# A change to a kernel

A Trainium2 kernel in Tile for eight cores. Each change is traced through the code before it is run; then its result is given, and at the end why.

## The inputs

From the reference program:

~~~python
kernel_name = 'mk_conv_preact_d4_conv_nchw32_r4_824ed0'
~~~

The reference program's inputs, by name, type and shape, before any split over the cores:

~~~text
x: bfloat16 [16, 32, 64, 64]
L0_conv_weights_r: bfloat16 [4, 32, 32, 8, 16]
L0_conv_weights_i: bfloat16 [4, 32, 32, 8, 16]
L1_conv_gain: bfloat16 [1, 6]
L2_conv_weight: bfloat16 [32, 32, 5, 5]
L3_conv_weights: bfloat16 [32, 32, 64, 64]
~~~

## The kernel

This version passes the check below. Parts that the changes do not touch are left out, as marked.

~~~python
import numpy as np
import ml_dtypes
from concourse import mybir
from concourse.libnrt import PhysicalAddress, get_dma_mask_from_physical, logical_to_physical_core_id
BF = mybir.dt.bfloat16
FP = mybir.dt.float32
ALU = mybir.AluOpType
ACT = mybir.ActivationFunctionType
AX = mybir.AxisListType
GROUPS = [list(range(8))]
ALL = ("core_a", "core_b", "hbm")
def input_shard_spec():
# ... lines 13 to 18 left out
def make_consts():
    C, F = {}, {}
    n = np.arange(64)
    th = 2*np.pi*np.outer(n, n)/64
    cos, sin = np.cos(th), np.sin(th)
    e2 = np.eye(2)
    kxs = list(range(14)) + list(range(50, 64))
    def fwd(halves, extra, order, dc):
        blk = {"r": cos, "-r": -cos, "i": -sin, "-i": sin}
        cols = []
        for a in range(2):
            for k in zip(*halves):
                for kk in k:
                    cols += [blk[order[a][0]][kk], blk[order[a][1]][kk]]
        if extra is not None:
            for a in range(2):
                cols += [blk[order[a][0]][extra], blk[order[a][1]][extra]]
        m = np.array(cols).T
        w = m.shape[1] + (2 if dc else 0)
        out = np.zeros((2, 64, 2, w))
        for p in range(2):
            out[p, :, p, :m.shape[1]] = m
            if dc:
                out[p, :, p, -1] = 0.5
                out[1-p, :, p, -1] = -0.5
        return out.reshape(128, 2*w)
    xo = (("i", "r"), ("-r", "i"))
    C["f0"] = fwd((kxs[:14], kxs[14:]), None, xo, True)
    bd = lambda m: np.kron(e2, m)
    il = lambda m: np.kron(m, e2)
    ib = lambda m: np.einsum("ij,bc->ibcj", m, e2).reshape(2*m.shape[0], 2*m.shape[1])
    c16, s16 = cos[:16].T.copy(), sin[:16].T.copy()
    c16z = c16.copy(); c16z[:, 0] = 0
    C["c0"], C["s0"], C["c0z"] = bd(c16), bd(s16), bd(c16z)
    o16 = np.zeros((64, 16)); o16[:, 0] = 1
    C["on0"] = bd(o16)
    C["avg"] = np.full((128, 128), 1/8192)
    C["ident"] = np.eye(128)
    al = np.full((16, 1), 2.0); al[0] = 1
    es = lambda r, i: np.concatenate([il(r), il(i)], 1)
    C["e0r"] = es(al*cos[:16], al*sin[:16])
    C["e0i"] = es(-al*sin[:16], al*cos[:16])
    def fin(cr, ci):
        K = cr.shape[0]
# ... lines 63 to 67 left out
        return np.concatenate(list(out.reshape(4, 4*K, 128)), 1)
    C["g0"] = fin(cos[kxs]/4096, -sin[kxs]/4096)
    q = np.arange(8)
    F8 = [np.ones(8)/np.sqrt(8)]
    fr = [0]
    for k in (1, 2, 3):
        F8 += [np.cos(2*np.pi*k*q/8)/2, np.sin(2*np.pi*k*q/8)/2]
        fr += [k, k]
    F8 += [np.cos(np.pi*q)/np.sqrt(8)]
    fr = np.array(fr + [4])
    B8 = np.kron(np.eye(8), np.array(F8).T)
    C["b1"] = bd(B8)
    C["b2"] = il(B8)
    C["b3"] = il(B8.T)
    hp = lambda m: np.einsum("ij,pq->pijq", m, e2).reshape(128, 128)
    C["b4"] = hp(B8.T)
    C["idp"] = hp(np.eye(64))
# ... lines 85 to 90 left out
    C["sob"] = np.tile(np.concatenate([sm, df], 1)/32, (2, 1))
    C["dw"], C["sw"] = il(df), il(sm)
    C["pavg"] = il(np.kron(np.eye(8), np.ones((8, 8)))/64)
    C["bones"] = il(np.ones((64, 64))/64)
    C["wtm"] = np.repeat(np.kron(np.eye(8), np.ones((8, 1))), 2, 0)
    pad = np.zeros((64, 68))
    for j, s in enumerate([1] + list(range(64)) + [62, 61, 2]):
        pad[s, j] = 1
    C["pad"] = il(pad)
# ... lines 100 to 107 stand in the diff
    C["c3"], C["s3"], C["c3z"], C["c3n"], C["on3"] = ib(cos), ib(sin), ib(c64z), ib(-cos), ib(o64)
    C["e3r"] = es(cos, sin)
    C["e3i"] = es(-sin, cos)
    cr = 2*cos[:32].copy(); cr[0] = 1
    ci = -2*sin[:32]; ci[0] = cos[32]
    g3 = np.zeros((2, 4, 4, 32, 4, 16))
    for o in range(4):
        for i, m in enumerate((cr/4096, ci/4096)):
            g3[i, :, o, :, o] = m.reshape(32, 16, 4).transpose(2, 0, 1)
    C["g3"] = np.concatenate(list(g3.reshape(8, 128, 64)), 1)
    c = np.arange(128) % 32
    F["q"] = (c[:, None]//2 == c[None]//2)/8192.0
    P, NB = 8, 6
    ky = np.arange(P, dtype=np.float32); ky = np.minimum(ky, P-ky)
    kx = np.arange(P//2+1, dtype=np.float32)
    r = np.sqrt(ky[:, None]**2 + kx[None]**2)
    r = np.clip(r/np.float32(np.sqrt(2.0*(P//2)**2)+1e-08), 0, 1).astype(np.float32)
    cen = np.linspace(0, 1, NB).astype(np.float32)
    w = np.maximum(1 - np.abs(r[None]-cen[:, None, None])/np.float32(1/(NB-1)), 0)
    w = w/(w.sum(0, keepdims=True)+1e-8)
    hf = (r >= 0.6).astype(np.float32)
    wk = w[:, fr][:, :, fr]
    hk = hf[fr][:, fr]
    F["mw"] = np.repeat(np.tile(np.transpose(wk, (2, 0, 1)), (8, 1, 1)), 2, 0).reshape(128, 48)
    F["hf"] = np.repeat(np.tile(0.5*hk.T, (8, 1)), 2, 0)
    F["gm"] = (np.arange(128)[:, None] % 32 // 2 == np.arange(16)[None]) * 1.0
    C["ones"] = np.ones((128, 1))
# ... lines 135 to 140 stand in the diff
def kernel(tc, ins, outs):
    nc = tc.nc
    x, out = ins["x"], outs[0]
    C, F = make_consts()
    V, S, T, G = nc.vector, nc.scalar, nc.tensor, nc.gpsimd
    with tc.sbuf_pool(name="sb", bufs=1) as sb, \
         tc.psum_pool(name="ps", bufs=5) as pp, \
         tc.psum_pool(name="pk", bufs=3) as pk, \
         tc.manual_schedule(engines={mybir.EngineType.PE, mybir.EngineType.Activation, mybir.EngineType.DVE}):
        mm, tp = T.matmul, T.transpose
        pid = nc.partition_id()
        def ps():
            return pp.tile([128, 512], FP, name="ps", tag="ps")
        def psb():
            return pp.tile([128, 1024], BF, name="ps", tag="ps")
        def psk():
            return pk.tile([128, 512], FP, name="pk", tag="pk")
        turn = [0]
        def evac(o, i):
            turn[0] += 1
            if turn[0] % 2:
                V.tensor_copy(o, i)
            else:
# ... lines 164 to 173 stand in the diff
            for n in names:
                m = np.zeros((128, C[n].shape[1]), np.float32)
                m[:C[n].shape[0]] = C[n]
                mats.append(m)
            arr = np.concatenate(mats, 1).astype(ml_dtypes.bfloat16)
            d = nc.inline_tensor(arr, name="cst_" + tag)
            t = sb.tile([128, arr.shape[1]], BF, name="cs_" + tag)
            eng.dma_start(out=t[:], in_=d[:, :])
            o = 0
            for n in names:
# ... lines 184 to 197 stand in the diff
            wr = ins["L0_conv_weights_r"][bs].rearrange("b i o x y -> i b (o x y)")
            wi = ins["L0_conv_weights_i"][bs].rearrange("b i o x y -> i b (o x y)")
            for row, ver, w in ((0, 0, wi), (0, 1, wr), (1, 0, wr), (1, 1, wi)):
                lo = hf * 64 + row * 32
                nc.sync.dma_start(out=W0[lo:lo + 32, :, ver].rearrange("i b o z -> i b (o z)"), in_=w)
        Wk = sb.tile([128, 32, 2, 64], BF, name="Wk")
        wv = ins["L3_conv_weights"].rearrange("(a b) c h w -> a h b c w", a=2)
        for c in range(0, 32, 16):
            for a in range(2):
# ... lines 207 to 221 stand in the diff
        S.activation(wq[:], wu[:, 0:1], ACT.Sqrt)
        def busy(n):
            p = psk()
# ... lines 225 to 243 stand in the diff
        def kevac(o, i, eng):
            kturn[0] += 1
            if eng == "V" or (eng is None and kturn[0] % 2):
                V.tensor_copy(o, i)
            else:
                S.copy(o, i)
        YK = sb.tile([128, 2, 132, 32], BF, name="YK", tag="k17")
        def kgen():
            eng = yield
            for c in range(32):
                p = psk()
                mm(p[:, 0:264], lhsT=Wk[:, c].rearrange("p a w -> p (a w)"), rhs=K["fk"], start=True, stop=True)
                kevac(YK[:, :, :, c], p[:, 0:264].rearrange("p (a k) -> p a k", a=2), eng)
                eng = yield
            for kp in range(17):
                p = psk()
                m = 128 if kp < 16 else 64
# ... lines 261 to 271 stand in the diff
        kit = kgen()
        next(kit)
        def ksteps(n, eng=None):
            for _ in range(n):
                kit.send(eng)
        def a2a(dst, src):
            with tc.collective(replica_groups=GROUPS, shared_outs=[dst[:]], sems=1) as cc:
                (recv,) = cc.sems
                cc.remote_dma_broadcast_einops(dst[:], src[:], remote_sem=recv, rearrange="R p S f -> S p R f")
                cc.wait_inc(recv, 16, acquire=[dst[:]])
        def rstd(name, mean, e2, n, eps=1e-5):
            v = sb.tile([128, n], FP, name=name + "_v")
            V.tensor_tensor(v[:], mean, mean, ALU.mult)
            V.scalar_tensor_tensor(v[:], e2, eps, v[:], ALU.add, ALU.subtract)
            r = sb.tile([128, n], FP, name=name + "_r")
            S.activation(r[:], v[:], ACT.Sqrt)
# ... lines 288 to 300 stand in the diff
                for hb in range(16):
                    mm(p[:, 2 * k:2 * k + 2], lhsT=t[:, 4 * hb:4 * hb + 4].rearrange("p h c -> p (h c)"),
                             rhs=K["on2"], start=hb == 0, stop=hb == 15)
            s = sb.tile([128, 4], FP, name=name + "_s")
            V.tensor_copy(s[:], p[:, 0:4])
            p2 = ps()
            mm(p2[:, 0:4], lhsT=Q, rhs=s[:], start=True, stop=True)
            ms = sb.tile([128, 4], FP, name=name + "_ms")
            V.tensor_copy(ms[:], p2[:, 0:4])
            return ms
        def stats1(p, xt, sq, gs):
            for k, t in enumerate((xt, sq)):
                for g in gs:
                    mm(p[:, 16 * k + g:16 * k + g + 1], lhsT=t[:, g], rhs=K["ones"], start=True, stop=True)
        x0f = x0[:].rearrange("p g b w -> p g (b w)")
        busy(10)
        sq0 = sb.tile([128, 16, 128], BF, name="sq0", tag="sq")
        Y0 = sb.tile([128, 114, 32], BF, name="Y0", tag="Y")
        pst = ps()
        def fwd(Y, xt, f, w, gs, eng):
            for g in gs:
                p = ps()
                mm(p[:, 0:2 * w], lhsT=xt[:, g], rhs=f, start=True, stop=True)
                o, i = Y[:, :, 2 * g:2 * g + 2].rearrange("p k c -> p c k"), p[:, 0:2 * w].rearrange("p (c k) -> p c k", c=2)
                if eng[g] == "V":
                    V.tensor_copy(o, i)
                else:
                    S.copy(o, i)
# ... lines 329 to 331 left out
                mm(pst[:, k * 256:(k + 1) * 256].rearrange("p (g b w) -> p g b w", g=16, b=2), lhsT=K["avg"],
                   rhs=tv[:, :, :, 8 * a:8 * a + 8], start=a == 0, stop=a == 7)
        e0 = "SVSVSSVSVSVSVSVS"
        V.tensor_tensor(sq0[:, 0:8], x0f[:, 0:8], x0f[:, 0:8], ALU.mult)
        fwd(Y0, x0f, K["f0"], 114, range(0, 8), e0)
        V.tensor_tensor(sq0[:, 8:16], x0f[:, 8:16], x0f[:, 8:16], ALU.mult)
        stat_mm(0, x0f)
        stat_mm(1, sq0[:])
# ... lines 340 to 347 stand in the diff
        def lhs(Y, col, n):
            return Y[:, col:col + n].rearrange("p k c -> p (k c)")
        for kp in range(14):
            o = pv[:, kp]
            if kp == 0:
                mm(o[0:64], lhsT=lhs(Y0, 0, 2), rhs=K["c0z"], start=True, stop=False)
                mm(o[0:64], lhsT=lhs(Y0, 112, 2), rhs=K["on0"], start=False, stop=False)
                mm(o[0:64], lhsT=lhs(Y0, 56, 2), rhs=K["s0"], start=False, stop=True)
                mm(o[64:128], lhsT=lhs(Y0, 2, 2), rhs=K["c0"], start=True, stop=False)
                mm(o[64:128], lhsT=lhs(Y0, 58, 2), rhs=K["s0"], start=False, stop=True)
            else:
                mm(o, lhsT=lhs(Y0, 4 * kp, 4), rhs=K["c0"], start=True, stop=False)
                mm(o, lhsT=lhs(Y0, 56 + 4 * kp, 4), rhs=K["s0"], start=False, stop=True)
        for b in range(2):
            V.tensor_scalar(X0[:, :, b].rearrange("p s k y -> p k s y"),
                            pv[:, :, b].rearrange("p k (s y) -> p k s y", y=2), r0[:, b:b + 1], None, ALU.mult)
        X0r = sb.tile([128, 8, 56], BF, name="X0r")
# ... lines 365 to 372 stand in the diff
        w0v = W0c[:].rearrange("p k y v o -> p k y (v o)")
        for kp in range(14):
            for y in range(2):
                for hf in range(2):
                    lo = 64 * hf
                    mm(pv0[lo:lo + 64, kp, y],
                             lhsT=w0v[lo:lo + 64, kp, y],
                             rhs=xr[lo:lo + 64, :, kp, y], start=True, stop=True)
        P0 = sb.tile([128, 8, 2, 2, 14], BF, name="P0")
        for y in range(2):
# ... lines 383 to 389 stand in the diff
        for k0 in range(0, 14, 7):
            p = psb()
            for kp in range(k0, k0 + 7):
                tp(p[0:32, (kp - k0) * 128:(kp - k0 + 1) * 128], d0v[:, :, kp], K["ident"])
            pv = p[0:32, 0:896].rearrange("p (k a m) -> p a m k", a=2, m=64)
            for a in range(2):
                evac(t0w[:, a, :, k0:k0 + 7], pv[:, a])
        Vs = sb.tile([112, 8, 2, 128], BF, name="Vs")
        t0f = T0[:].rearrange("p r o a k -> p r (o a k)")
        for q0 in range(0, 8, 2):
            p = ps()
# ... lines 401 to 405 left out
        x1 = sb.tile([128, 16, 128], BF, name="x1")
        x0q = x0[:].rearrange("p (q a) b w -> p a q w b", a=2)
        x1q = x1[:].rearrange("p (q a) (w b) -> p a q w b", a=2, b=2)
        pst = ps()
        sq1 = sb.tile([128, 16, 128], BF, name="sq1", tag="sq")
        for gb in range(2):
            for qh in range(2):
                p = ps()
                for r in range(2):
                    mm(p[:], lhsT=K["g0"][0:112, (2 * r + gb) * 128:(2 * r + gb + 1) * 128],
                             rhs=Vs[:, 4 * qh:4 * qh + 4, r], start=r == 0, stop=r == 1)
                V.tensor_tensor(x1q[:, gb, 4 * qh:4 * qh + 4], p[:].rearrange("p (q w b) -> p q w b", b=2, w=64),
                                x0q[:, gb, 4 * qh:4 * qh + 4], ALU.add)
                gs = slice(8 * qh + gb, 8 * qh + gb + 7, 2)
# ... lines 420 to 430 stand in the diff
        p = ps()
        mm(p[:, 0:64], lhsT=AVF, rhs=sm1[:].rearrange("p k g b -> p (k g b)"), start=True, stop=True)
# ... lines 433 to 484 stand in the diff
        V.tensor_copy(Srb[:], Sr[:])
# ... lines 486 to 499 stand in the diff
        V.scalar_tensor_tensor(mx[:, 2:3], mx[:, 0:1], 1e-6, mx[:, 1:2], ALU.add, ALU.subtract)
# ... lines 501 to 522 stand in the diff
            for j in range(4):
                g = g0 + j
                mm(p[:, 128 * j:128 * j + 128], lhsT=A2[:, 2 * g:2 * g + 2].rearrange("p c h -> p (c h)"), rhs=K["b3"], start=True, stop=True)
            S.copy(A3[:, g0:g0 + 4].rearrange("p g m -> p (g m)"), p[:])
        sq2 = sb.tile([128, 64, 32], BF, name="sq2", tag="sq")
        x2 = sb.tile([128, 68, 32], BF, name="x2")
        for g0 in range(0, 16, 4):
            p = ps()
            for j in range(4):
                g = g0 + j
                mm(p[:, 128 * j:128 * j + 128], lhsT=A3[:, g], rhs=K["b4"], start=True, stop=False)
                mm(p[:, 128 * j:128 * j + 128], lhsT=x1[:, g], rhs=K["idp"], start=False, stop=True)
            (V.tensor_copy if g0 % 8 else S.copy)(x2[:, 1:65, 2 * g0:2 * g0 + 8].rearrange("p h (g c) -> p g h c", c=2),
                                                  p[:].rearrange("p (g h c) -> p g h c", g=4, c=2))
            xs = x2[:, 1:65, 2 * g0:2 * g0 + 8]
            V.tensor_tensor(sq2[:, :, 2 * g0:2 * g0 + 8], xs, xs, ALU.mult)
# ... lines 539 to 544 stand in the diff
        X4 = sb.tile([128, 17, 68, 2], BF, name="X4")
        for i0 in range(0, 17, 3):
            n = min(3, 17 - i0)
            p = ps()
            for j in range(n):
                mm(p[:, 136 * j:136 * j + 136], lhsT=x2[:, 4 * (i0 + j):4 * (i0 + j) + 4].rearrange("p h c -> p (h c)"),
                         rhs=K["pad"], start=True, stop=True)
            pv = p[:, 0:136 * n].rearrange("p (i w b) -> p i w b", b=2, w=68)
# ... lines 553 to 558 stand in the diff
            pv = p[:].rearrange("p (o h r) -> p o h r", h=4, r=4)
            for j in range(4):
                n = 0
                for dib in range(2):
                    for v in range(5):
# ... lines 564 to 580 stand in the diff
            for j in range(8):
# ... lines 582 to 604 stand in the diff
            for j in range(n):
                kp = k0 + j
                o = p[:, 128 * j:128 * j + 128]
                if kp == 0:
                    mm(o[0:64], lhsT=lhs(Y3, 0, 2), rhs=K["c3z"], start=True, stop=False)
                    mm(o[0:64], lhsT=lhs(Y3, 132, 2), rhs=K["on3"], start=False, stop=False)
                    mm(o[0:64], lhsT=lhs(Y3, 64, 2), rhs=K["s3"], start=False, stop=True)
                    mm(o[64:128], lhsT=lhs(Y3, 2, 2), rhs=K["c3"], start=True, stop=False)
                    mm(o[64:128], lhsT=lhs(Y3, 66, 2), rhs=K["s3"], start=False, stop=True)
                elif kp == 16:
                    mm(o[0:64], lhsT=lhs(Y3, 128, 2), rhs=K["s3"], start=True, stop=False)
                    mm(o[0:64], lhsT=lhs(Y3, 130, 2), rhs=K["c3n"], start=False, stop=True)
                else:
                    mm(o, lhsT=lhs(Y3, 4 * kp, 4), rhs=K["c3"], start=True, stop=False)
                    mm(o, lhsT=lhs(Y3, 64 + 4 * kp, 4), rhs=K["s3"], start=False, stop=True)
            m = 64 if k0 == 16 else 128
            pv = p[0:m, 0:128 * n].rearrange("p (j b s k) -> p b s j k", b=2, s=8, k=8)
            V.tensor_scalar(X3[0:m, :, 0, k0:k0 + n], pv[:, 0], r3[0:m, 0:1], None, ALU.mult)
# ... lines 623 to 634 stand in the diff
            pv = p[:].rearrange("p (k w r) -> p k w r", k=4, w=8)
            for j in range(4):
                kp = k0 + j
# ... lines 638 to 644 stand in the diff
        a2a(D3, P3[:].rearrange("p s w b k -> p s (w b k)"))
        busy(2)
        xr = sb.tile([128, 4, 4, 128], BF, name="xr", tag="t1")
        for q in range(4):
            p = psb()
            for hl in range(4):
                tp(p[:, 128 * hl:128 * hl + 128], x3[:, 8 * q:8 * q + 8, hl::4].rearrange("p c h -> p (c h)"), K["ident"])
            evac(xr[:, q].rearrange("p l m -> p (l m)"), p[:, 0:512])
        busy(3)
        d3v = D3[:].rearrange("p r (z k) -> p (r z) k", k=16)
        T3 = sb.tile([128, 2, 32, 2, 16], BF, name="T3")
        for k0 in range(0, 16, 8):
# ... lines 657 to 701 stand in the diff
~~~

## The check

Each version is built for the chip and then run in the instruction-level simulator with its race detector on. The run must end, and the outputs must be finite and agree with the reference within bounds. A version can fail by a data race, a semaphore race, a deadlock, NaN or inf, wrong values, a read of memory that it has not written, or a refusal by the build. The simulator fills memory that was never written with NaN and refuses most reads of bytes that still belong to an earlier tile. Tile gives a tile its slot at its first write; tiles of one tag take their slots in the order in which the code first writes them, while other ready work may be reordered; a deadlock over slots is found when the kernel is built.

## Change 1, to the kernel above

~~~diff
--- before.py
+++ after.py
@@ -100,8 +100,8 @@
     C["on2"] = il(np.ones((64, 1)))
     half = (range(16), range(16, 32))
     C["fk"] = fwd(half, 32, (("-i", "r"), ("r", "i")), False)
-    C["k1"] = bd(np.concatenate([cos, -sin], 1))
-    C["k2"] = bd(np.concatenate([sin, cos], 1))
+    C["k1"] = bd(cos)
+    C["k2"] = bd(sin)
     C["f3"] = fwd(half, 32, xo, True)
     c64z = cos.copy(); c64z[:, 0] = 0
     o64 = np.zeros((64, 64)); o64[:, 0] = 1
@@ -135,6 +135,8 @@
     F["sg"] = np.where(np.arange(128) // 32 % 2 == 0, -1.0, 1.0)[:, None]
     F["bm"] = np.tile(np.eye(2), (64, 1))
     F["avf"] = np.full((128, 128), 1/8192)
+    C["b2n"] = -np.sqrt(8)*C["b2"]
+    F["sob1"] = np.tile(-C["sob"].sum(0, keepdims=True), (128, 1))
     return C, F
 FIRST = ("f0", "avg", "c0", "s0", "c0z", "on0", "fk", "ones")
 SECOND = ("k1", "k2", "ident", "e0r", "e0i", "g0")
@@ -164,10 +166,9 @@
                 S.copy(o, i)
         x0 = sb.tile([128, 16, 2, 64], BF, name="x0")
         xv = x.rearrange("b (g p) h w -> p h g b w", p=2)
-        def load_x(g):
+        for b in range(2):
             for p in range(2):
-                for b in range(2):
-                    (nc.sync if p else nc.scalar).dma_start(out=x0[64 * p:64 * p + 64, g:g + 8, b], in_=xv[p][:, g:g + 8, b])
+                (nc.sync if p else nc.scalar).dma_start(out=x0[64 * p:64 * p + 64, :, b], in_=xv[p][:, :, b])
         K = {}
         def load_consts(names, tag, eng):
             mats = []
@@ -184,14 +185,13 @@
                 K[n] = t[:, o:o + C[n].shape[1]]
                 o += C[n].shape[1]
         load_consts(FIRST, "a", nc.sync)
-        load_x(0)
-        load_x(8)
-        fp = np.concatenate([F["q"], F["mw"], F["hf"], F["gm"], F["sg"], F["bm"], F["avf"]], 1).astype(np.float32)
+        fp = np.concatenate([F["q"], F["mw"], F["hf"], F["gm"], F["sg"], F["bm"], F["avf"], -F["sg"], F["sob1"]], 1).astype(np.float32)
         fd = nc.inline_tensor(fp, name="cst_f")
         ft = sb.tile([128, fp.shape[1]], FP, name="cs_f")
         nc.sync.dma_start(out=ft[:], in_=fd[:, :])
         Q, MW, HF, GM, SG = ft[:, 0:128], ft[:, 128:176], ft[:, 176:184], ft[:, 184:200], ft[:, 200:201]
-        BM, AVF = ft[:, 201:203], ft[:, 203:331]
+        SOB1 = ft[:, 332:460]
+        BM, AVF, SG2 = ft[:, 201:203], ft[:, 203:331], ft[:, 331:332]
         W0 = sb.tile([128, 2, 2, 32, 16], BF, name="W0")
         for hf in range(2):
             bs = slice(0, 4, 3) if hf == 0 else slice(1, 3)
@@ -207,15 +207,16 @@
                 for b in range(2):
                     nc.sync.dma_start(out=Wk[64 * a:64 * a + 64, c:c + 16, b], in_=wv[a][:, b, c:c + 16])
         load_consts(SECOND, "b", nc.sync)
-        load_consts(tuple(n for n in C if n not in FIRST + SECOND), "c", nc.sync)
         V2 = sb.tile([128, 32, 8, 5], BF, name="V2")
         G.memset(V2[:], 0.0)
-        cw = ins["L2_conv_weight"].rearrange("o c u v -> c o (u v)")
-        for hr in range(4):
-            nc.sync.dma_start(
-                out=V2[32 * hr:32 * hr + 32, :, hr:hr + 5, :].rearrange("c o u v -> c o (u v)"), in_=cw)
         gn = sb.tile([128, 6], BF, name="gn")
         nc.sync.dma_start(out=gn[:], in_=ins["L1_conv_gain"][0:1, :].to_broadcast([128, 6]))
+        def late_loads():
+            load_consts(tuple(n for n in C if n not in FIRST + SECOND), "c", nc.scalar)
+            cw = ins["L2_conv_weight"].rearrange("o c u v -> c o (u v)")
+            for hr in range(4):
+                nc.scalar.dma_start(
+                    out=V2[32 * hr:32 * hr + 32, :, hr:hr + 5, :].rearrange("c o u v -> c o (u v)"), in_=cw)
         wu = sb.tile([128, 512], BF, name="wu")
         V.memset(wu[:], 0.0)
         wq = sb.tile([128, 1], FP, name="wq")
@@ -225,19 +226,20 @@
             for _ in range(n):
                 mm(p[:], lhsT=wu[:, 0:128], rhs=wu[:], start=True, stop=True)
         W0c = sb.tile([128, 14, 2, 2, 32], BF, name="W0c")
-        KB = sb.tile([128, 16, 8, 2, 8, 8], BF, name="KB", tag="big")
-        KN = sb.tile([128, 8, 16, 8], BF, name="KN")
+        KB = sb.tile([128, 16, 8, 2, 2, 8, 4], BF, name="KB", tag="big")
+        KN = sb.tile([128, 8, 2, 2, 8, 4], BF, name="KN")
         G.memset(KN[:], 0.0)
-        V.memset(KB[0:64, :, :, 1].rearrange("p k w r m -> p (k w) (r m)"), 0.0)
-        G.memset(KB[64:128, :, :, 0].rearrange("p k w r m -> p (k w) (r m)"), 0.0)
+        V.memset(KB[0:64, 0:12, :, 1].rearrange("p k w v r m -> p (k w) (v r m)"), 0.0)
+        G.memset(KB[0:64, 12:16, :, 1].rearrange("p k w v r m -> p (k w) (v r m)"), 0.0)
+        G.memset(KB[64:128, :, :, 0].rearrange("p k w v r m -> p (k w) (v r m)"), 0.0)
         def relay0():
             for bd, lo, n in ((0, 0, 6), (1, 6, 8)):
                 o = W0c[:, lo:lo + n].rearrange("p k y v o -> p v o k y")
                 i = W0[:, bd, :, :, 0:2 * n].rearrange("p v o (k y) -> p v o k y", y=2)
                 V.tensor_scalar(o[:, 0], i[:, 0], SG, None, ALU.mult)
                 V.tensor_copy(o[:, 1], i[:, 1])
-        Ks = sb.tile([128, 8, 17, 8, 2, 4], BF, name="Ks")
-        G.memset(Ks[64:128, :, 16].rearrange("p s w a v -> p s (w a v)"), 0.0)
+        Ks = sb.tile([128, 8, 17, 8, 4], BF, name="Ks")
+        G.memset(Ks[64:128, :, 16].rearrange("p s w o -> p s (w o)"), 0.0)
         X3 = sb.tile([128, 8, 2, 17, 8], BF, name="X3")
         G.memset(X3[64:128, :, :, 16], 0.0)
         kturn = [0]
@@ -261,11 +263,10 @@
                 for a in range(2):
                     for i, n in ((0, "k1"), (1, "k2")):
                         col = 64 * i + 4 * kp if kp < 16 else 128 + 2 * i
-                        mm(p[0:m, a * 256:(a + 1) * 256], lhsT=YK[:, a, col:col + m // 32].rearrange("p k c -> p (k c)"),
+                        mm(p[0:m, a * 128:(a + 1) * 128], lhsT=YK[:, a, col:col + m // 32].rearrange("p k c -> p (k c)"),
                            rhs=K[n], start=i == 0, stop=i == 1)
-                for a in range(2):
-                    kevac(Ks[0:m, :, kp, :, a].rearrange("p s k v -> p v s k"),
-                          p[0:m, a * 256:(a + 1) * 256].rearrange("p (v s k) -> p v s k", v=4, s=8), eng)
+                kevac(Ks[0:m, :, kp].rearrange("p s k o -> p o s k"),
+                      p[0:m, 0:256].rearrange("p (o s k) -> p o s k", o=4, s=8), eng)
                 eng = yield
             while True:
                 yield
@@ -288,13 +289,16 @@
             V.reciprocal(r[:], r[:])
             return r
         bw = lambda t: t.rearrange("p g (b w) -> p g b w", b=2)
+        out_r = {}
         def rstd_c(name, ms):
             t = sb.tile([128, 4, 16], FP, name=name + "_t")
             V.tensor_tensor(t[:].rearrange("p (k b) g -> p k b g", k=2), ms[:].rearrange("p (k g b) -> p k b g", g=16, b=2),
                             GM.unsqueeze(1).unsqueeze(1).to_broadcast([128, 2, 2, 16]), ALU.mult)
+            yield
             s = sb.tile([128, 4], FP, name=name + "_sel")
             V.tensor_reduce(s[:], t[:], AX.X, ALU.add)
-            return rstd(name, s[:, 0:2], s[:, 2:4], 2)
+            yield
+            out_r[name] = rstd(name, s[:, 0:2], s[:, 2:4], 2)
         def stats_w(name, xt, sq):
             p = ps()
             for k, t in enumerate((xt, sq)):
@@ -340,8 +344,12 @@
         fwd(Y0, x0f, K["f0"], 114, range(8, 14), e0)
         ms0 = sb.tile([128, 64], FP, name="ms0")
         V.tensor_reduce(ms0[:], pst[:].rearrange("p (k w) -> p k w", w=8), AX.X, ALU.add)
-        r0 = rstd_c("n0", ms0)
+        c0 = rstd_c("n0", ms0)
+        next(c0)
         fwd(Y0, x0f, K["f0"], 114, range(14, 16), e0)
+        for _ in c0:
+            pass
+        r0 = out_r["n0"]
         X0 = sb.tile([128, 8, 2, 14, 2], BF, name="X0")
         p = ps()
         pv = p[:, 0:448].rearrange("p (k b y) -> p k b y", b=2, y=16)
@@ -365,8 +373,9 @@
         a2a(X0r, X0[:].rearrange("p s b k y -> p s (b k y)"))
         ksteps(2)
         relay0()
-        ksteps(8)
-        busy(3)
+        ksteps(10)
+        late_loads()
+        busy(1)
         xr = X0r[:].rearrange("p r (b k y) -> p (r b) k y", k=14, y=2)
         p = ps()
         pv0 = p[:, 0:448].rearrange("p (k y r) -> p k y r", k=14, y=2)
@@ -383,7 +392,8 @@
             evac(P0[:, :, y].rearrange("p s b k -> p k s b"), pv0[:, :, y].rearrange("p k (s b) -> p k s b", b=2))
         D0 = sb.tile([128, 8, 56], BF, name="D0")
         a2a(D0, P0[:].rearrange("p s y b k -> p s (y b k)"))
-        ksteps(18)
+        ksteps(12)
+        busy(2)
         d0v = D0[:].rearrange("p r (z k) -> p (r z) k", k=14)
         T0 = sb.tile([32, 2, 32, 2, 14], BF, name="T0")
         t0w = T0[:].rearrange("p r o a k -> p a (r o) k")
@@ -420,11 +430,18 @@
                 S.activation(sq1[:, gs], x1[:, gs], ACT.Square)
                 if (gb, qh) != (0, 0):
                     stats1(pst, x1, sq1, last)
-                else:
-                    ksteps(2)
+                ksteps(2, "S")
                 last = range(8 * qh + gb, 8 * qh + gb + 7, 2)
-        busy(2)
+        busy(1)
         stats1(pst, x1, sq1, last)
+        ksteps(4, "S")
+        mt = sb.tile([128, 6, 8], FP, name="mt")
+        V.tensor_tensor(mt[:], MW.rearrange("p (n k) -> p n k", k=8), gn[:].unsqueeze(2).to_broadcast([128, 6, 8]), ALU.mult)
+        m0 = sb.tile([128, 8], FP, name="m0")
+        V.tensor_reduce(m0[:], mt[:].rearrange("p n k -> p k n"), AX.X, ALU.add)
+        V.tensor_scalar(m0[:], m0[:], 0.0, None, ALU.max)
+        m1 = sb.tile([128, 8], FP, name="m1")
+        V.tensor_tensor(m1[:], m0[:], HF, ALU.mult)
         sm1 = sb.tile([128, 2, 16, 2], FP, name="sm1")
         V.tensor_tensor(sm1[:], pst[:, 0:32].rearrange("p (k g) -> p k g", k=2).unsqueeze(3).to_broadcast([128, 2, 16, 2]),
                         BM.unsqueeze(1).unsqueeze(1).to_broadcast([128, 2, 16, 2]), ALU.mult)
@@ -433,52 +450,58 @@
         ms1 = sb.tile([128, 64], FP, name="ms1")
         V.tensor_copy(ms1[:], p[:, 0:64])
         r1 = rstd("n1", ms1[:, 0:32], ms1[:, 32:64], 32)
-        nm1 = sb.tile([128, 32], FP, name="nm1")
-        V.scalar_tensor_tensor(nm1[:], ms1[:, 0:32], -1.0, r1[:], ALU.mult, ALU.mult)
         x1n = sb.tile([128, 16, 128], BF, name="x1n")
         wbv = lambda t, g, n: t[:, g:g + n].rearrange("p g (w b) -> p g w b", b=2)
         gb4 = lambda t, g, n: t[:, 2 * g:2 * g + 2 * n].rearrange("p (g b) -> p g b", b=2).unsqueeze(2).to_broadcast([128, n, 64, 2])
-        pe = ps()
-        A1 = sb.tile([128, 32, 64], BF, name="A1", tag="t1")
         def norm_v(g, n):
             V.tensor_tensor(wbv(x1n, g, n), wbv(x1, g, n), gb4(r1[:], g, n), ALU.mult)
-            V.tensor_tensor(wbv(x1n, g, n), wbv(x1n, g, n), gb4(nm1[:], g, n), ALU.add)
-        def norm_s(g, n):
-            for h in range(g, g + n):
-                for b in range(2):
-                    k = 2 * h + b
-                    S.activation(x1n[:, h, b::2], x1[:, h, b::2], ACT.Identity, bias=nm1[:, k:k + 1], scale=r1[:, k:k + 1])
-        gorder = []
-        for j in range(2):
-            norm_v(2 * j, 2)
-            norm_s(10 + 3 * j, 3)
-            gorder += [2 * j, 2 * j + 1, 10 + 3 * j, 11 + 3 * j, 12 + 3 * j]
-        norm_v(4, 3)
-        norm_v(7, 3)
-        gorder += [4, 5, 6, 7, 8, 9]
-        for n, g in enumerate(gorder):
+        def norm_s(g):
+            for b in range(2):
+                k = 2 * g + b
+                S.activation(x1n[:, g, b::2], x1[:, g, b::2], ACT.Copy, scale=r1[:, k:k + 1])
+        pe = ps()
+        norm_v(0, 2)
+        norm_v(2, 2)
+        norm_v(4, 4)
+        norm_v(8, 3)
+        norm_v(11, 2)
+        for g in (13, 14, 15):
+            norm_s(g)
+        mrb = sb.tile([128, 16, 2], FP, name="mrb")
+        V.tensor_tensor(mrb[:], ms1[:, 0:32].rearrange("p (g b) -> p g b", b=2), r1[:].rearrange("p (g b) -> p g b", b=2), ALU.mult)
+        V.tensor_tensor(mrb[:], mrb[:], BM.unsqueeze(1).to_broadcast([128, 16, 2]), ALU.mult)
+        mrs = sb.tile([128, 1], FP, name="mrs")
+        V.tensor_reduce(mrs[:], mrb[:].rearrange("p g b -> p (g b)"), AX.X, ALU.add)
+        mrg = sb.tile([128, 16], FP, name="mrg")
+        V.tensor_reduce(mrg[:], mrb[:], AX.X, ALU.add)
+        mrh = sb.tile([128, 2, 16], BF, name="mrh")
+        V.tensor_copy(mrh[:, 0], mrg[:])
+        V.tensor_tensor(mrh[:, 1], mrg[:], mrh[:, 0], ALU.subtract)
+        for n, g in enumerate((0, 1, 2, 3, 13, 4, 5, 6, 7, 14, 8, 9, 10, 15, 11, 12)):
             mm(pe[:, 0:128], lhsT=x1n[:, g], rhs=K["sob"], start=n == 0, stop=n == 15)
-        p1 = []
-        for g0 in range(0, 16, 4):
-            p = ps()
-            for j in range(4):
-                mm(p[:, 128 * j:128 * j + 128], lhsT=x1n[:, g0 + j], rhs=K["b1"], start=True, stop=True)
-            p1.append(p)
-        p = pe
         xm = sb.tile([128, 128], BF, name="xm")
-        V.tensor_copy(xm[:], p[:, 0:128])
+        V.scalar_tensor_tensor(xm[:], SOB1, mrs[:], pe[:, 0:128], ALU.mult, ALU.add)
         p = psk()
         mm(p[:, 0:64], lhsT=K["dw"], rhs=xm[:, 0:64], start=True, stop=True)
         mm(p[:, 64:128], lhsT=K["sw"], rhs=xm[:, 64:128], start=True, stop=True)
+        p1 = []
+        for g0 in range(0, 16, 4):
+            q = ps()
+            for j in range(4):
+                mm(q[:, 128 * j:128 * j + 128], lhsT=x1n[:, g0 + j], rhs=K["b1"], start=True, stop=True)
+            p1.append(q)
+        A1 = sb.tile([128, 32, 64], BF, name="A1", tag="t1")
+        def a1(k):
+            S.copy(A1[:, 8 * k:8 * k + 8].rearrange("p c h -> p (c h)"), p1[k][:])
         ed = sb.tile([128, 128], FP, name="ed")
         S.activation(ed[:], p[:, 0:128], ACT.Square)
+        a1(0)
         e2 = sb.tile([128, 64], FP, name="e2")
-        for k in range(2):
-            S.copy(A1[:, 8 * k:8 * k + 8].rearrange("p c h -> p (c h)"), p1[k][:])
         V.scalar_tensor_tensor(e2[:], ed[:, 0:64], 1e-6, ed[:, 64:128], ALU.add, ALU.add)
         S.activation(e2[:], e2[:], ACT.Sqrt)
-        for k in range(2, 4):
-            S.copy(A1[:, 8 * k:8 * k + 8].rearrange("p c h -> p (c h)"), p1[k][:])
+        a1(1)
+        a1(2)
+        a1(3)
         Sr = sb.tile([128, 8], FP, name="Sr")
         V.tensor_reduce(Sr[:], e2[:].rearrange("p (t a) -> p t a", a=8), AX.X, ALU.add)
         Srb = sb.tile([128, 8], BF, name="Srb")
@@ -486,14 +509,18 @@
         Sx = sb.tile([128, 8, 8], BF, name="Sx")
         V.tensor_tensor(Sx[:], Srb[:].unsqueeze(2).to_broadcast([128, 8, 8]),
                         K["wtm"].unsqueeze(1).to_broadcast([128, 8, 8]), ALU.mult)
-        p2 = []
-        for c0 in range(0, 32, 8):
-            p = ps()
-            mm(p[:], lhsT=K["b2"], rhs=A1[:, c0:c0 + 8], start=True, stop=True)
-            p2.append(p)
         p = psk()
         mm(p[:, 0:64], lhsT=K["bones"], rhs=Sx[:].rearrange("p a b -> p (a b)"), start=True, stop=True)
         mm(p[:, 64:72], lhsT=K["pavg"], rhs=Srb[:], start=True, stop=True)
+        p2 = []
+        A2 = sb.tile([128, 32, 64], BF, name="A2", tag="t2")
+        for k in range(4):
+            q = ps()
+            mm(q[:], lhsT=K["b2"], rhs=A1[:, 8 * k:8 * k + 8], start=True, stop=False)
+            for i in range(2):
+                mm(q[:].rearrange("p (g z k) -> p g z k", g=4, k=8)[:, :, :, 0], lhsT=K["b2n"],
+                   rhs=mrh[:, i, 4 * k:4 * k + 4].unsqueeze(2).to_broadcast([128, 4, 16]), start=False, stop=i == 1)
+            p2.append(q)
         mx = sb.tile([128, 4], FP, name="mx")
         V.tensor_reduce(mx[:, 0:1], p[:, 0:64], AX.X, ALU.max)
         V.tensor_reduce(mx[:, 1:2], p[:, 0:64], AX.X, ALU.min)
@@ -501,22 +528,12 @@
         V.reciprocal(mx[:, 3:4], mx[:, 2:3])
         ee = sb.tile([128, 8], FP, name="ee")
         V.tensor_scalar(ee[:], p[:, 64:72], mx[:, 1:2], mx[:, 3:4], ALU.subtract, ALU.mult)
-        mt = sb.tile([128, 6, 8], FP, name="mt")
-        V.tensor_tensor(mt[:], MW.rearrange("p (n k) -> p n k", k=8), gn[:].unsqueeze(2).to_broadcast([128, 6, 8]), ALU.mult)
-        m0 = sb.tile([128, 8], FP, name="m0")
-        V.tensor_reduce(m0[:], mt[:].rearrange("p n k -> p k n"), AX.X, ALU.add)
-        V.tensor_scalar(m0[:], m0[:], 0.0, None, ALU.max)
-        m1 = sb.tile([128, 8], FP, name="m1")
-        V.tensor_tensor(m1[:], m0[:], HF, ALU.mult)
         Gm = sb.tile([128, 8, 8], FP, name="Gm")
         V.tensor_tensor(Gm[:], ee[:].unsqueeze(2).to_broadcast([128, 8, 8]), m1[:].unsqueeze(1).to_broadcast([128, 8, 8]), ALU.mult)
         V.tensor_tensor(Gm[:], Gm[:], m0[:].unsqueeze(1).to_broadcast([128, 8, 8]), ALU.add)
-        ksteps(5, "S")
-        A2 = sb.tile([128, 32, 64], BF, name="A2", tag="t2")
+        gmf = Gm[:].rearrange("p a b -> p (a b)").unsqueeze(1).to_broadcast([128, 8, 64])
         for k in range(4):
-            V.tensor_tensor(A2[:, 8 * k:8 * k + 8], p2[k][:].rearrange("p (c h) -> p c h", h=64),
-                            Gm[:].rearrange("p a b -> p (a b)").unsqueeze(1).to_broadcast([128, 8, 64]), ALU.mult)
-        ksteps(4, "S")
+            V.tensor_tensor(A2[:, 8 * k:8 * k + 8], p2[k][:].rearrange("p (c h) -> p c h", h=64), gmf, ALU.mult)
         A3 = sb.tile([128, 16, 128], BF, name="A3", tag="t3")
         for g0 in range(0, 16, 4):
             p = ps()
@@ -539,6 +556,7 @@
         for d, s_ in ((0, 2), (65, 63), (66, 62), (67, 3)):
             G.tensor_copy(x2[:, d], x2[:, s_])
         ms2 = stats_w("n2", x2[:, 1:65], sq2[:])
+        ksteps(5, "S")
         r2 = rstd("n2", ms2[:, 0:2], ms2[:, 2:4], 2)
         nb2 = sb.tile([128, 2], FP, name="nb2")
         V.scalar_tensor_tensor(nb2[:], ms2[:, 0:2], -1.0, r2[:], ALU.mult, ALU.mult)
@@ -553,6 +571,29 @@
             V.tensor_scalar(X4[:, i0:i0 + n, :, 0], pv[:, :, :, 0], r2[:, 0:1], nb2[:, 0:1], ALU.mult, ALU.add)
             S.activation(X4[:, i0:i0 + n, :, 1], pv[:, :, :, 1], ACT.Identity, bias=nb2[:, 1:2], scale=r2[:, 1:2])
         sq3 = sb.tile([128, 32, 64], BF, name="sq3", tag="sq")
+        Kr = sb.tile([128, 8, 17, 8, 4], BF, name="Kr")
+        Kx = sb.tile([128, 8, 17, 8, 4], BF, name="Kx")
+        def k_exchange():
+            a2a(Kr[:].rearrange("p r k w m -> p r (k w m)"), Ks[:].rearrange("p s k w a -> p s (k w a)"))
+            for lo in range(0, 128, 64):
+                for i in range(2):
+                    nc.sync.dma_start(out=Kx[lo + 32 * i:lo + 32 * i + 32].rearrange("p r k w m -> p (r k w m)"),
+                                      in_=Kr[lo + 32 - 32 * i:lo + 64 - 32 * i].rearrange("p r k w m -> p (r k w m)"))
+        def krelay(v, k, n):
+            src = Kx if v else Kr
+            for hf in range(2):
+                ph = slice(64 * hf, 64 * hf + 64)
+                if k == 16:
+                    if hf:
+                        continue
+                    o, i = KN[ph, :, hf, v].rearrange("p w r m -> p r w m"), src[ph, :, 16]
+                else:
+                    o = KB[ph, k:k + n, :, hf, v].rearrange("p k w r m -> p r (k w) m")
+                    i = src[ph, :, k:k + n].rearrange("p r k w m -> p r (k w) m")
+                if v:
+                    V.tensor_scalar(o, i, SG2[ph], None, ALU.mult)
+                else:
+                    V.tensor_copy(o, i)
         x3 = sb.tile([128, 32, 64], BF, name="x3")
         for h0 in range(0, 16, 4):
             p = ps()
@@ -564,17 +605,17 @@
                         mm(pv[:, :, j], lhsT=X4[:, h0 + j + dib, 4 - v:68 - v].rearrange("p w b -> p (w b)"),
                                  rhs=V2[:, :, 4 - 4 * dib:8 - 4 * dib, v], start=n == 0, stop=n == 9)
                         n += 1
-            ksteps(5 if h0 < 8 else 0, "S")
+            if h0 == 0:
+                ksteps(8)
+                k_exchange()
             o = x3[:, :, 4 * h0:4 * h0 + 16]
             V.tensor_tensor(o, p[:].rearrange("p (o h) -> p o h", h=16),
                             x2[:, 1 + 4 * h0:17 + 4 * h0].rearrange("p h c -> p c h"), ALU.add)
             V.tensor_tensor(sq3[:, :, 4 * h0:4 * h0 + 16], o, o, ALU.mult)
-        Kr = sb.tile([128, 8, 17, 8, 8], BF, name="Kr", tag="k17")
-        a2a(Kr[:].rearrange("p r k w m -> p r (k w m)"), Ks[:].rearrange("p s k w a v -> p s (k w a v)"))
-        def krelay(k, n):
-            for hf in range(2):
-                V.tensor_copy(KB[64 * hf:64 * hf + 64, k:k + n, :, hf].rearrange("p k w r m -> p r (k w) m"),
-                              Kr[64 * hf:64 * hf + 64, :, k:k + n].rearrange("p r k w m -> p r (k w) m"))
+            if h0 == 8:
+                krelay(0, 16, 1)
+                krelay(0, 0, 8)
+                krelay(0, 8, 8)
         x3h = sb.tile([128, 16, 128], BF, name="x3h")
         for g0 in range(0, 16, 8):
             p = psb()
@@ -582,23 +623,30 @@
                 tp(p[:, 128 * j:128 * j + 128], x3[:, 2 * (g0 + j):2 * (g0 + j) + 2].rearrange("p c h -> p (c h)"), K["ident"])
             for j in range(0, 8, 4):
                 (V.tensor_copy if j else S.copy)(x3h[:, g0 + j:g0 + j + 4].rearrange("p g m -> p (g m)"), p[:, 128 * j:128 * j + 512])
-        Y3 = sb.tile([128, 134, 32], BF, name="Y3", tag="Y")
         pst = ps()
-        e3 = "SVSVSVSVSSVSSVSS"
-        fwd(Y3, x3h, K["f3"], 134, range(0, 8), e3)
         for k, t in enumerate((x3, sq3)):
             for g in range(16):
                 mm(pst[:, 32 * k + 2 * g:32 * k + 2 * g + 2], lhsT=t[:, 2 * g:2 * g + 2].rearrange("p c h -> p (c h)"),
                    rhs=K["on2"], start=True, stop=True)
         sm3 = sb.tile([128, 64], FP, name="sm3")
+        ms3 = sb.tile([128, 64], FP, name="ms3")
+        Y3 = sb.tile([128, 134, 32], BF, name="Y3", tag="Y")
+        e3 = "SVSVSVSVSVSVSVSS"
+        fwd(Y3, x3h, K["f3"], 134, range(0, 4), e3)
         V.tensor_copy(sm3[:], pst[:, 0:64])
-        p = ps()
-        mm(p[:, 0:64], lhsT=AVF, rhs=sm3[:], start=True, stop=True)
-        ms3 = sb.tile([128, 64], FP, name="ms3")
-        fwd(Y3, x3h, K["f3"], 134, range(8, 12), e3)
-        V.tensor_copy(ms3[:], p[:, 0:64])
-        r3 = rstd_c("n3", ms3)
+        p3 = ps()
+        mm(p3[:, 0:64], lhsT=AVF, rhs=sm3[:], start=True, stop=True)
+        fwd(Y3, x3h, K["f3"], 134, range(4, 8), e3)
+        V.tensor_copy(ms3[:], p3[:, 0:64])
+        fwd(Y3, x3h, K["f3"], 134, range(8, 10), e3)
+        c3 = rstd_c("n3", ms3)
+        next(c3)
+        fwd(Y3, x3h, K["f3"], 134, range(10, 12), e3)
+        next(c3)
         fwd(Y3, x3h, K["f3"], 134, range(12, 16), e3)
+        for _ in c3:
+            pass
+        r3 = out_r["n3"]
         for k0 in range(0, 17, 4):
             n = min(4, 17 - k0)
             p = ps()
@@ -623,12 +671,12 @@
             S.activation(X3[0:m, :, 1, k0:k0 + n], pv[:, 1], ACT.Copy, scale=r3[0:m, 1:2])
         X3r = sb.tile([128, 8, 272], BF, name="X3r")
         a2a(X3r, X3[:].rearrange("p s b k w -> p s (b k w)"))
-        V.tensor_copy(KN[0:64, :, 0:8].rearrange("p w r m -> p r w m"), Kr[0:64, :, 16])
-        for k in range(0, 16, 4):
-            krelay(k, 4)
+        krelay(1, 16, 1)
+        for k in range(0, 16, 8):
+            krelay(1, k, 8)
         busy(8)
         xr3 = X3r[:].rearrange("p r (b k w) -> p (r b) k w", k=17, w=8)
-        kr3 = KB[:].rearrange("p k w a r m -> p k w (a r m)")
+        kr3 = KB[:].rearrange("p k w a v r m -> p k w (a v r m)")
         P3 = sb.tile([128, 8, 8, 2, 16], BF, name="P3", tag="t2")
         for k0 in range(0, 16, 4):
             p = ps()
@@ -638,7 +686,7 @@
                 for w in range(8):
                     mm(pv[:, j, w], lhsT=kr3[:, kp, w], rhs=xr3[:, :, kp, w], start=True, stop=kp > 0)
                     if kp == 0:
-                        mm(pv[:, j, w], lhsT=KN[:, w].rearrange("p r m -> p (r m)"), rhs=xr3[:, :, 16, w], start=False, stop=True)
+                        mm(pv[:, j, w], lhsT=KN[:, w].rearrange("p a v r m -> p (a v r m)"), rhs=xr3[:, :, 16, w], start=False, stop=True)
             for j in range(4):
                 evac(P3[:, :, :, :, k0 + j].rearrange("p s w b -> p w s b"), pv[:, j].rearrange("p w (s b) -> p w s b", b=2))
         D3 = sb.tile([128, 8, 256], BF, name="D3", tag="t3")
@@ -657,45 +705,59 @@
             p = psb()
             for j in range(8):
                 tp(p[:, 128 * j:128 * j + 128], d3v[:, :, k0 + j], K["ident"])
-            pv = p[:].rearrange("p (k a o r) -> p r a o k", a=2, o=32, r=2)
+            pv = p[:].rearrange("p (k a r o) -> p r a o k", a=2, o=32, r=2)
             for r in range(2):
                 evac(T3[:, r, :, :, k0:k0 + 8].rearrange("p o a k -> p a o k"), pv[:, r])
         U3 = sb.tile([128, 8, 2, 128], BF, name="U3")
         t3f = T3[:].rearrange("p r o a k -> p r (o a k)")
         of = sb.tile([128, 4, 2, 4, 64], BF, name="of")
-        for q in range(4):
-            p = ps()
+        pf = [None]
+        def inverse(q, j):
+            if j == 0:
+                pf[0] = ps()
+            p = ps()
+            for r, e in ((0, "e3r"), (1, "e3i")):
+                mm(p[:, 0:256], lhsT=t3f[:, r, 128 * (2 * q + j):128 * (2 * q + j) + 128], rhs=K[e], start=r == 0, stop=r == 1)
+            S.copy(U3[:, 2 * q + j].rearrange("p r w -> p (r w)"), p[:, 0:256])
+        def final(q, j):
+            p = pf[0]
+            for hl in range(4):
+                for r in range(2):
+                    mm(p[64 * j:64 * j + 64, 128 * hl:128 * hl + 128], lhsT=K["g3"][:, (4 * r + hl) * 64:(4 * r + hl) * 64 + 64],
+                       rhs=U3[:, 2 * q + j, r], start=r == 0, stop=r == 1)
+        def finish(q, lo, hi):
+            V.tensor_tensor(of[lo:hi, q].rearrange("p b l w -> p l w b"),
+                            pf[0][lo:hi].rearrange("p (l w b) -> p l w b", l=4, b=2),
+                            xr[lo:hi, q].rearrange("p l (w b) -> p l w b", b=2), ALU.add)
+        inverse(0, 0)
+        final(0, 0)
+        finish(0, 0, 64)
+        inverse(0, 1)
+        final(0, 1)
+        finish(0, 64, 128)
+        for q in range(1, 4):
             for j in range(2):
-                for r, e in ((0, "e3r"), (1, "e3i")):
-                    mm(p[:, j * 256:(j + 1) * 256], lhsT=t3f[:, r, 128 * (2 * q + j):128 * (2 * q + j) + 128], rhs=K[e],
-                       start=r == 0, stop=r == 1)
-            V.tensor_copy(U3[:, 2 * q].rearrange("p r w -> p (r w)"), p[:, 0:256])
-            S.copy(U3[:, 2 * q + 1].rearrange("p r w -> p (r w)"), p[:, 256:512])
-            p = ps()
-            for hl in range(4):
-                for j in range(2):
-                    for r in range(2):
-                        mm(p[64 * j:64 * j + 64, 128 * hl:128 * hl + 128], lhsT=K["g3"][:, (4 * r + hl) * 64:(4 * r + hl) * 64 + 64],
-                           rhs=U3[:, 2 * q + j, r], start=r == 0, stop=r == 1)
-            V.tensor_tensor(of[:, q].rearrange("p b l w -> p l w b"), p[:].rearrange("p (l w b) -> p l w b", l=4, b=2),
-                            xr[:, q].rearrange("p l (w b) -> p l w b", b=2), ALU.add)
+                inverse(q, j)
+                final(q, j)
+            finish(q, 0, 128)
         every = sb.tile([128, 4, 7, 512], BF, name="every", tag="big")
         ov = out.rearrange("b (q c) (h l) w -> q (c h) b (l w)", q=4, l=4)
-        with tc.collective(replica_groups=GROUPS, shared_outs=[every[:]], sems=4) as cc:
-            for q in range(4):
+        chunks = [(0, 0, 64), (0, 64, 128), (1, 0, 128), (2, 0, 128), (3, 0, 128)]
+        with tc.collective(replica_groups=GROUPS, shared_outs=[every[:]], sems=5) as cc:
+            for n, (q, lo, hi) in enumerate(chunks):
                 for arm in tc.SwitchCoreId([mybir.EngineType.Pool], n=512):
                     rank = arm.logical % 8
                     base = arm.logical - rank
                     at = [logical_to_physical_core_id(base + r, arm.node_id_4) for r in range(8)]
                     if rank:
                         pa = PhysicalAddress.from_phys(at[0], node_id=arm.node_id_4)
-                        cc.remote_dma(every[:, q, rank - 1], of[:, q].rearrange("p b l w -> p (b l w)"),
-                                      remote_sem=cc.sems[q], pid=pa.pnc, routing_id=pa.rid,
+                        cc.remote_dma(every[lo:hi, q, rank - 1], of[lo:hi, q].rearrange("p b l w -> p (b l w)"),
+                                      remote_sem=cc.sems[n], pid=pa.pnc, routing_id=pa.rid,
                                       dma_engine_mask=get_dma_mask_from_physical(arm.pa.phys, at[0]))
                     else:
-                        cc.wait_entry_barrier(synchronizes=[every[:, q]])
-                        cc.wait_inc(cc.sems[q], sum(bin(get_dma_mask_from_physical(a, at[0])).count("1") for a in at[1:]),
-                                    acquire=[every[:, q]])
+                        cc.wait_entry_barrier(synchronizes=[every[lo:hi, q]])
+                        cc.wait_inc(cc.sems[n], sum(bin(get_dma_mask_from_physical(a, at[0])).count("1") for a in at[1:]),
+                                    acquire=[every[lo:hi, q]])
                 with tc.If(pid == 0):
-                    nc.sync.dma_start(out=ov[q][:, 0:2], in_=of[:, q].rearrange("p b l w -> p b (l w)"))
-                    nc.sync.dma_start(out=ov[q][:, 2:16], in_=every[:, q].rearrange("p r (b f) -> p (r b) f", b=2))
+                    nc.sync.dma_start(out=ov[q][lo:hi, 0:2], in_=of[lo:hi, q].rearrange("p b l w -> p b (l w)"))
+                    nc.sync.dma_start(out=ov[q][lo:hi, 2:16], in_=every[lo:hi, q].rearrange("p r (b f) -> p (r b) f", b=2))
~~~

### Trace

**Step 1. Hunks.**
- Constants: `k1`, `k2` shrink to [128,128]. `b2n` joins C; `-F["sg"]` and `sob1` join the fp32 table `ft`.
- Loads: `x0` comes in four DMAs ahead of the tables. The third constant set and the `V2` taps move into `late_loads` on the ACT queue.
- `KB`, `KN`, `Ks` get new shapes; `rstd_c` becomes a generator.
- The `ksteps` and `busy` calls move.
- Norm 1 loses its mean term, which returns through `mrs`/`SOB1` and `mrh`/`b2n`.
- `Kr` loses tag `k17`, `Kx` is new, and `krelay` takes `v`.
- The `T3` unpacking changes, the tail is split by half, and the last collective has five chunks and five semaphores.

**Step 2. Tables.** `ft` columns: 128+48+8+16+1 = 201, `bm` to 203, `avf` to 331, `-sg` at 331, `sob1` 332:460. `SOB1 = ft[:, 332:460]` and `SG2 = ft[:, 331:332]` match. `sob` is 128 wide, as `xm[:, 0:64]` and `xm[:, 64:128]` require.

**Step 3. Is any constant read before `late_loads`?** Before that call come f0, avg, c0, s0, c0z, on0 and fk, all in FIRST. The first 12 `ksteps` use only fk. `b1`, `sob`, `b2n` and `pad` come afterwards, and k1, k2 and ident are in SECOND. The `V2` taps follow `G.memset(V2[:], 0.0)` as an ordinary tracked overwrite. Nothing is read early.

**Step 4. Generator count.** `kgen` has 32+17 = 49 useful steps. New calls: 2, 10, 12, then 2 in each of four (gb,qh) trips, 4, 5, 8, which gives 2+10+12+8+4+5+8 = 49. The last one, `ksteps(8)` at `h0 == 0`, stands directly before `k_exchange()`, so all of `Ks` is written. The 32 `YK` steps end exactly with the gb/qh loop, before the first kp step.

**Step 5. Algebra of the halved kernel transform.** `fk` columns 4kp..4kp+3 hold (sin, cos) for two frequencies; columns 64+4kp hold (cos, −sin). With k1 = cos and k2 = sin, row e=0 gives S·cos + C·sin = −Im, and e=1 gives C·cos − S·sin = Re. The removed columns gave (Re, Im). Does `Kx` rebuild them? `Kx[lo+32i:...]` takes `Kr[lo+32-32i:...]`, so e0 gets Re and e1 gets −Im. `SG2` is +1 on e0 and −1 on e1, hence (Re, Im). It agrees.

**Step 6. Indices of that path.** `p[0:m, 0:256]` is (a, b, s, k), viewed as o=4, s=8, k=8; o = 2a+b is the rank's channel. The `Ks` view is [m,4,8,8] on both sides. For kp=16, m=64, and rows 64:128 are zeroed by the memset of `Ks[64:128, :, 16]`, so the exchange reads written bytes. `krelay(v,0,8)`: out [64, 8 r, 64, 4], in the same; k stride 1024 and w stride 128 merge. `KN` with hf=0 is [64,8,8,4] on both sides, and hf=1 stays zero. The `KB` memsets cover 0:12 and 12:16 of half 1 on rows 0:64, and half 0 on rows 64:128; the copies fill the rest with both v. Partition starts of data and `SG2[ph]` are both 0 or both 64.

Output rows are half·64 + v·32 + r·4 + m. After the transpose, "(k a r o)" with r=2, o=32 reads half, v, channel in that order. The old order was "(o r)" with v innermost, and the new columns put v outside, so the unpacking matches.

**Step 7. `Kr`, `Kx` and space.** `Kr` no longer reuses `YK`'s slot, so no release is involved. Each is 8·17·8·4·2 = 8704 bytes; `Ks` falls from 17408 to 8704. Growth is about 8.3 KiB. Adding the printed tiles: constants 11286, `ft` 1840, `KB` 32768, `YK` 16896, `Ks`/`Kr`/`Kx` 26112, and the others give near 201 to 203 thousand bytes against about 212992 usable by the Trainium skill's SBUF page. The margin is about 10 KB. Left-out lines might hold tiles, but no printed line refers to an unknown one.

**Step 8. Can the exchange hang?** V waits for `Kr` in `krelay(0, ...)` at `h0 == 8`. The exchange needs only `Ks`, whose V copies stand earlier in V's order, on each core alike. `Kx` is filled by sync DMAs reading `Kr`, after `acquire=[dst[:]]`; the v=1 relays come after the `X3r` exchange is issued. No cycle appears.

**Step 9. Mean removal.** `x1n` is now x·r. In `pe`, the output partition is (w b), so the missing term is −Σ_g m·r of the partition's parity times column sums of `sob`; `mrb` is masked by `BM`, `mrs` sums it, `SOB1` carries the minus. `scalar_tensor_tensor` has just one PSUM tensor input, `pe`. For the `F8` transform, a constant gives √8·m·r at k=0 of each h block; `b2n` = −√8·b2 applied to `mrh` subtracts it. The view "(g z k)" has g=4, z=16, k=8, and `mrh[:, i, 4*k:4*k+4]` gives the same four groups. The hi/lo split keeps the mean accurate.

**Step 10. Accumulation bits there.** The full-bank matmul has start=True, setting bits on 512 columns; the strided ones have start=False and add on 64 of them. By the Trainium skill's PSUM page a strided output touches only its addressed columns, and `last_mm` changes nothing, so the other columns hold valid data.

**Step 11. PSUM slots at norm 1.** `pe` plus four `p1` fill five slots. The first `p2` takes `pe`'s after `xm`; the others follow `a1(1)` and later, which are S copies waiting only on `p1` and on the `e2` chain from `dw`/`sw`. Those matmuls precede `b1` on PE. The `bones` matmul uses the other pool and waits on `Sx`, which does not need `p2`. No cycle.

**Step 12. Norm 3.** `fwd` ranges 0–4, 4–8, 8–10, 10–12, 12–16 cover 16. `e3` has 16 letters. `next(c3)` twice, then the loop, reaches `out_r`. `c0` is drained before `r0`.

**Step 13. Tail bank.** `final(0,1)` writes rows 64:128 of the bank that `finish(0, 0, 64)` reads at 0:64. Different quadrants do not collide, and start clears only written quadrants. Each hl pair finishes before the next start. For q=1..3 `pf` is a new tile, read once.

**Step 14. Final collective.** Chunks cover (0,0:64), (0,64:128) and three full q. Each has its own semaphore index 0..4 with `sems=5`, and each barrier, wait and store uses the same [lo:hi, q]. "(c h)" slices at 64 cleanly (h step 256, c step 4096). The wait counts mask bits, not rows; whether a 64-row transfer uses every masked engine lies in the builder, but 64 rows divide among any power-of-two count.

**Step 15. Weighing.** No fault was found. The riskiest new access is the v=1 half of `KB` through `Kx`; it is closed by the swap `Kr[lo + 32 - 32 * i:...]` with `SG2[ph]`. Residual doubt lies in the 64-row remote chunks and the unseen space. The forecast is a pass.

Verdict before the run: it passes the check (chance of passing: 83 in 100).

### Result

The version passed the check.

## Why change 1 passed

A near version read memory that it had not written, or went out of bounds:

~~~text
concourse.bass_interp.WorkerFailure: Worker process crashed during simulation: 3 (exit code 1), 8 (exit code 1)
Worker 3 raised RuntimeError: Attempt to read data for sbuf tensor Ks_156 (id: 19) accessed memory that's partially uninitialized
(The other workers' errors are in this exception's `raised`, and on stderr.)
~~~

From that version to this one:

~~~diff
--- before.py
+++ after.py
@@ -374,5 +374,5 @@
         ksteps(2)
         relay0()
-        ksteps(8)
+        ksteps(10)
         late_loads()
         busy(1)
@@ -557,4 +557,5 @@
             G.tensor_copy(x2[:, d], x2[:, s_])
         ms2 = stats_w("n2", x2[:, 1:65], sq2[:])
+        ksteps(5, "S")
         r2 = rstd("n2", ms2[:, 0:2], ms2[:, 2:4], 2)
         nb2 = sb.tile([128, 2], FP, name="nb2")
@@ -606,5 +607,5 @@
                         n += 1
             if h0 == 0:
-                ksteps(7)
+                ksteps(8)
                 k_exchange()
             o = x3[:, :, 4 * h0:4 * h0 + 16]
@@ -615,4 +616,5 @@
                 krelay(0, 16, 1)
                 krelay(0, 0, 8)
+                krelay(0, 8, 8)
         x3h = sb.tile([128, 16, 128], BF, name="x3h")
         for g0 in range(0, 16, 8):
~~~

The place where this could most easily have broken is the driving of `kgen` by hand. It has 49 useful steps: `for c in range(32)` writes `YK`, then `for kp in range(17)` writes `Ks`. Nothing in the code ties the scattered `ksteps` calls to that total, yet `k_exchange()` reads every byte of `Ks`.

In this version the calls give 2 + 10 + 12 + 4·2 + 4 + 5 + 8 = 49. The last, `ksteps(8)` at `h0 == 0`, stands directly before `k_exchange()`, so kp = 16 is written. Its rows 64:128, which the step leaves out (m = 64), come from `G.memset(Ks[64:128, :, 16]...)`.

The near version had `ksteps(8)`, no `ksteps(5, "S")` after `stats_w("n2", ...)`, and `ksteps(7)`: 2 + 8 + 12 + 8 + 4 + 7 = 41. After the 32 `YK` steps only nine remain, so kp 0 to 8 are written and 9 to 16 are not, apart from the zeroed half of 16. The message says "sbuf tensor Ks_156 ... partially uninitialized", which fits. The only printed reader of `Ks` is the source of `a2a` in `k_exchange()`; the message does not name the reader. The near version also lacked `krelay(0, 8, 8)`, which left the v = 0 blocks of `KB` unwritten for kp 8 to 15; that is a second fault, read only later by the `kr3` matmuls, and not the one reported.

The deciding rule, that unwritten bytes may as a rule not be read, comes from the check and the message; the count comes from the code.

The trace in hindsight. Step 4 decided it: its sum, 2+10+12+8+4+5+8 = 49, recounts correctly, and it notes that the last call comes before `k_exchange()`. The near run confirms that this count is what protects `Ks`.



Step 7 rested partly on left-out lines: its space total assumed that they hold no further tile. Step 14 left to the builder whether a 64-row remote chunk uses every masked engine. The pass settles both for the build and the simulator; the chip was not run. Step 15 named the `Kx` path as the riskiest access; its swap and sign do recount correctly, but the near run broke earlier, at `Ks`.

To carry over. When a change moves or resizes the calls that drive a hand-stepped generator, add up all the steps taken before the first reader of its output and compare with the number of steps that the generator needs.
